# A change to a kernel

A Trainium2 kernel in raw Bass. Each change is traced through the code before it is run; then its result is given, and at the end why.

## The inputs

From the reference program:

~~~python
kernel_name = 'mk_adj_resnorm_d4_adj_r2_9ef161'
~~~

The reference program's inputs, by name, type and shape:

~~~text
x: float32 [64, 128, 384]
adj: float32 [64, 128, 128]
L0_gnn_W_left: float32 [384, 384]
L0_gnn_b_left: float32 [384]
L0_gnn_W_self: float32 [384, 384]
L0_gnn_b_self: float32 [384]
L0_gnn_W_right: float32 [384, 384]
L0_gnn_b_right: float32 [384]
L0_gnn_gamma: float32 [384]
L0_gnn_beta: float32 [384]
L1_gnn_Wq: float32 [384, 384]
L1_gnn_Wk: float32 [384, 384]
L1_gnn_Wv: float32 [384, 384]
L1_gnn_bv: float32 [384]
L1_gnn_Wo: float32 [384, 384]
L1_gnn_bo: float32 [384]
L2_gnn_W_left: float32 [2, 384, 384]
L2_gnn_W_right: float32 [2, 384, 384]
L2_gnn_W_lin: float32 [2, 384, 384]
L2_gnn_b_lin: float32 [2, 384]
L2_gnn_ln_a: float32 [2, 384]
L2_gnn_ln_b: float32 [2, 384]
L3_gnn_Wl: float32 [2, 384, 384]
L3_gnn_bl: float32 [2, 384]
L3_gnn_Ws: float32 [2, 384, 384]
L3_gnn_bs: float32 [2, 384]
L3_gnn_Wr: float32 [2, 384, 384]
L3_gnn_br: float32 [2, 384]
L3_gnn_ln_w: float32 [2, 384]
L3_gnn_ln_b: float32 [2, 384]
~~~

## The kernel

This version passes the check below. Parts that the changes do not touch are left out, as marked.

~~~python
import concourse.bass as bass
from concourse import mybir
from contextlib import ExitStack
G, N, D = 64, 128, 384
KT = D // 128
U = 4
HEADS, HEAD = 12, 32
HV = HEAD + 1
NB = 13
LO_ROW = 32
NG = 11
fp32 = mybir.dt.float32
# ... lines 13 to 19 left out
def is_live(K, c):
    return not isinstance(K, int) or 0 <= 2 * K + c < G
def steps(eng, body, tail, head=1):
    for c in range(-head, 2 * U):
        body(0, c)
    with eng.Fori(U, LAST - U // 2 + 1, U // 2) as K:
        for c in range(U):
            body(K, c)
    for c in range(U + tail):
        body(LAST, c)
# ... lines 30 to 32 left out
        core = Core(nc, ctx, x_in, adj_in, w_in, bias_in, gain_in)
        digcn(core, 0, x_in, x_in, scratch[0], bias=0, gain=0, closing=True)
        attention(core, 1, scratch[0], scratch[1])
        exp_gnn(core, 2, scratch[1], None, scratch[2], gain=2, bias=5)
        exp_gnn(core, 3, scratch[2], scratch[1], scratch[3], gain=4, bias=6)
        digcn(core, 4, scratch[3], None, scratch[4], bias=7, gain=6, closing=False)
        digcn(core, 5, scratch[4], scratch[3], out, bias=10, gain=8, closing=True)
WEIGHTS = [(0, 3), (3, 4), (7, 3), (10, 3), (13, 3), (16, 3)]
class Core:
    def __init__(self, nc, ctx, x_in, adj_in, w_in, bias_in, gain_in):
        self.nc, self.ctx, self.sems, self.phases_with = nc, ctx, {}, {}
        self.adj_in, self.w_in, self.bias_in, self.gain_in = adj_in, w_in, bias_in, gain_in
        self.ident = self.sb("ident", [128, 128])
# ... lines 46 to 55 left out
        self.banks = [ctx.enter_context(nc.psum_tensor(f"bank{i}", [128, 512], fp32)) for i in range(8)]
    def scalar(self, k):
        return self.scalars[:, k:k + 1]
    def sb(self, name, shape, dt=fp32):
        return self.ctx.enter_context(self.nc.sbuf_tensor(name, shape, dt))
# ... lines 61 to 74 left out
    def split_hi(self, act, n, m):
        act.wait_ge(self.sem(f"w_loaded{m}"), 16 * self.uses(n, m))
        act.activation(self.w_hi[:, n % 2, m], self.w_raw[:, m], ACT.Copy).then_inc(self.sem(f"w_hi{m}"), 1)
    def split_lo(self, pool, n, m):
        pool.wait_ge(self.sem(f"w_hi{m}"), self.uses(n, m))
        pool.tensor_tensor(self.w_lo[:, n % 2, m], self.w_raw[:, m],
                           self.w_hi[:, n % 2, m].bitcast(fp32), ALU.subtract).then_inc(self.sem(f"w_lo{m}"), 1)
# ... lines 82 to 84 left out
FIRST, OTHERS = slice(0, 3), slice(3, NB)
def bias_hi(core, act, raw, rows):
    act.wait_ge(core.sem("bias_clear"), 1 if rows is FIRST else 2)
    for p in (0, LO_ROW):
        act.activation(core.bias[p:p + 1, rows], raw[p:p + 1, rows], ACT.Copy).then_inc(core.sem("bias_hi"), 1)
def bias_lo(core, dve, raw, rows):
    dve.wait_ge(core.sem("bias_hi"), 2 if rows is FIRST else 4)
    p = slice(LO_ROW, LO_ROW + 1)
    dve.tensor_tensor(core.bias[p, rows], raw[p, rows], core.bias[p, rows].bitcast(fp32), ALU.subtract)\
# ... lines 94 to 98 left out
def setup_gpsimd(core, pool):
    s = core.sem
    for t in (core.ident, core.upper, core.lower, core.lowtri):
        pool.memset(t[:, :], 0.0 if t is core.ident else 1.0).then_inc(s("consts"), 1)
    pool.wait_ge(s("consts"), 4)
    for t, op, fill in ((core.ident, ALU.not_equal, 1.0), (core.lowtri, ALU.is_ge, 0.0), (core.lower, ALU.is_gt, 0.0)):
# ... lines 105 to 116 left out
def setup_vector(core, dve, raw):
    for rows in (FIRST, OTHERS):
        dve.memset(core.bias[:, rows].bitcast(fp32), 0.0).then_inc(core.sem("bias_clear"), 1)
# ... lines 120 to 123 left out
class Phase:
    def __init__(self, core, n):
        self.core, self.n, self.used = core, n, set()
# ... lines 127 to 134 left out
    def upto(self, name, K, c, per=1, extra=0):
        if isinstance(K, int):
            c = min(c, G - 1 - 2 * K)
        count = K * (2 * per) + (self.base(name) + c + 1) * per + extra
        return max(count, 0) if isinstance(K, int) else count
    def pairs(self, name, K, c, per=1, extra=0):
        if isinstance(K, int):
            c = min(c, G - 1 - 2 * K)
        count = K * per + (self.base(name) // 2 + c // 2 + 1) * per + extra
        return max(count, 0) if isinstance(K, int) else count
    def moved(self, name, K, c, slots, per):
        count = K * (2 * per // slots) + (self.base(f"{name}{c % slots}") // slots + c // slots + 1) * per
        return max(count, 0) if isinstance(K, int) else count
def mm3(pe, out, lhs, rhs, first, last):
    pe.matmul(out, lhs[0], rhs[0], start=first, stop=False)
    pe.matmul(out, lhs[0], rhs[1], start=False, stop=False)
    return pe.matmul(out, lhs[1], rhs[0], start=False, stop=last)
def tile_of(dram, K, c):
# ... lines 153 to 158 stand in the diff
    S, T, B = ph.sem, ph.upto, ph.moved
    temper = float(D) ** -0.5
    wh, wl = core.w_hi[:, n % 2], core.w_lo[:, n % 2]
    bT, bS, bL, bR, bH, bE, bC = (core.banks[i] for i in range(7))
    with ExitStack() as lc:
        sb = lambda name, shape, dt=fp32: lc.enter_context(nc.sbuf_tensor(f"{name}_{n}", shape, dt))
# ... lines 165 to 167 left out
        xT = [sb(f"xT{i}", [128, 2, KT, N], fp32r) for i in "hl"]
        xT32 = sb("xT32", [128, 2, KT, N])
# ... lines 170 to 183 left out
        MX, NM, ES, DS, RS, RI, DG = range(7)
# ... lines 185 to 188 left out
        with nc.Block() as block:
            @block.sync
            def _(sp):
                if n == 0:
                    setup_sync(core, sp, bias_raw)
                result, event = (o, "o") if closing else (y, "y")
                def body(K, c):
                    if is_live(K, c - 4):
# ... lines 197 to 205 stand in the diff
                        sp.dma_start(adj[:, sl], tile_of(core.adj_in, K, c + 2)).then_inc(S(f"adjacency{sl}"), 16)
                    if isinstance(K, int) and K == 0 and c == 0:
                        if n == 0:
                            sp.dma_start(core.gain[:, :, :], core.gain_in.unsqueeze(0).to_broadcast([128, NG, D]))\
                                .then_inc(core.sem("gain_loaded"), 16)
                        if n + 1 < len(WEIGHTS):
                            core.load_weights(sp, n + 1)
                    if closing and is_live(K, c + 1):
                        sp.wait_ge(S("y"), T("y", K, c + 1 - U))
                        sl = (c + 1) % U
                        sp.dma_start(res[:, sl], tile_of(res_src, K, c + 1)).then_inc(S(f"residual{sl}"), 16)
                steps(sp, body, 4, head=3)
# ... lines 218 to 220 left out
            def _(pe):
                pe.wait_ge(core.sem("consts"), 8 + len(SCALARS))
                def project(K, bank, m, c):
# ... lines 224 to 228 left out
                    for kt in range(KT):
                        last = mm3(pe, bank[:, 0:D], [v[:, c % 2, kt] for v in xT],
                                   [wh[:, m, kt], wl[:, m, kt]], False, kt == KT - 1)
                    return last
                def body(K, c):
                    if is_live(K, c):
                        pe.wait_ge(S("xT32"), T("xT32", K, c))
                        pe.wait_ge(S("exp"), T("exp", K, c - 1))
                        for kt in range(KT):
                            last = pe.matmul(bS[:, 0:N], xT32[:, c % 2, kt], xT32[:, c % 2, kt],
                                             start=kt == 0, stop=kt == KT - 1)
                        last.then_inc(S("scores"), 1)
                        pe.wait_ge(S("xT_lo"), T("xT_lo", K, c))
                        pe.wait_ge(S("hL_lo"), T("hL_lo", K, c - 1))
                        project(K, bL, 0, c).then_inc(S("hL_ps"), 1)
                    if is_live(K, c - 1):
                        pe.wait_ge(S("delta"), T("delta", K, c - 1))
                        pe.wait_ge(S("eT"), T("eT", K, c - 2))
                        pe.transpose(bE[:, 0:N], delta[:, (c - 1) % 2], core.ident[:, :]).then_inc(S("eT_ps"), 1)
# ... lines 248 to 261 stand in the diff
                    if is_live(K, c - 1):
                        pe.wait_ge(S("eT_lo"), T("eT_lo", K, c - 1))
                        pe.wait_ge(S("hL_lo"), T("hL_lo", K, c - 1))
                        pe.wait_ge(S("hR_lo"), T("hR_lo", K, c - 1))
                        pe.wait_ge(S("z"), T("z", K, c - 2))
                        mm3(pe, bC[:, 0:D], [v[:, 0] for v in eTs], [v[:, (c - 1) % 2] for v in hL], True, False)
                        mm3(pe, bC[:, 0:D], [v[:, 1] for v in eTs], [v[:, (c - 1) % 2] for v in hR], False, True)\
                            .then_inc(S("ctx"), 1)
                steps(pe, body, 1)
            @block.scalar
            def _(act):
                if n == 0:
                    setup_scalar(core, act, bias_raw)
                def body(K, c):
# ... lines 276 to 278 left out
                    if is_live(K, c):
# ... lines 280 to 283 left out
                        act.activation(hL[0][:, c % 2], bL[:, 0:D], ACT.Copy).then_inc(S("hL_hi"), 1)
                    if is_live(K, c - 2):
                        act.wait_ge(S("nmr"), T("nmr", K, c - 2))
                        act.activation(t[:, (c - 2) % 2], z[:, (c - 2) % 2], ACT.Identity, bias=col(c - 2, NMR),
                                       scale=col(c - 2, RSTD)).then_inc(S("t"), 1)
                    if is_live(K, c - 1):
                        act.wait_ge(S("eT"), T("eT", K, c - 1))
                        act.activation(eTs[0][:, :, :], eT[:, :, :], ACT.Copy).then_inc(S("eT_hi"), 1)
                    if is_live(K, c):
# ... lines 293 to 301 stand in the diff
                        act.activation(o[:, (c - 3) % 2], y[:, (c - 3) % 2], ACT.Identity, bias=col(c - 3, NMR2),
                                       scale=col(c - 3, RSTD2)).then_inc(S("o"), 1)
                    if is_live(K, c):
                        act.wait_ge(S("self_ps"), T("self_ps", K, c))
                        act.wait_ge(S("diag"), T("diag", K, c))
                        act.wait_ge(S("z"), T("z", K, c - 2))
                        act.activation(selfp[:, c % 2], bH[:, 0:D], ACT.Copy, scale=col(c, DG)).then_inc(S("self"), 1)
                steps(act, body, 3)
            @block.gpsimd
            def _(pool):
                if n == 0:
                    setup_gpsimd(core, pool)
                def body(K, c):
# ... lines 315 to 320 left out
                    if is_live(K, c - 3) and closing:
                        pool.wait_ge(S("agg2"), T("agg2", K, c - 3))
                        pool.tensor_tensor(col(c - 3, VE2), col(c - 3, AG2 + 1), core.scalar(EPS_OUTER), ALU.add).then_inc(S("veps2"), 1)
                        pool.wait_ge(S("veps2"), T("veps2", K, c - 3))
                        pool.tensor_tensor(col(c - 3, RSTD2), col(c - 3, VE2), core.scalar(INV_SQRT), ALU.pow).then_inc(S("rstd2"), 1)
                    if is_live(K, c - 1):
# ... lines 327 to 332 stand in the diff
                        tt = t[:, (c - 2) % 2]
                        pool.tensor_tensor(tt, tt, core.gain[:, gain], ALU.mult).then_inc(S("gained"), 1)
                        pool.wait_ge(S("gained"), T("gained", K, c - 2))
                        pool.tensor_tensor(tt, tt, core.gain[:, gain + 1], ALU.add).then_inc(S("shifted"), 1)
                steps(pool, body, 3)
            @block.vector
            def _(dve):
                if n == 0:
                    setup_vector(core, dve, bias_raw)
                def body(K, c):
# ... lines 343 to 349 left out
                    if is_live(K, c):
                        dve.wait_ge(S("scores"), T("scores", K, c))
# ... lines 352 to 362 left out
                    if is_live(K, c - 3):
                        dve.wait_ge(S("shifted"), T("shifted", K, c - 3))
                        if closing:
                            dve.wait_ge(S(f"residual{(c - 3) % U}"), B("residual", K, c - 3, U, 16))
                            dve.scalar_tensor_tensor(y[:, (c - 3) % 2], t[:, (c - 3) % 2], 0.0, res[:, (c - 3) % U],
                                                     op0=ALU.max, op1=ALU.add).then_inc(S("y"), 1)
                        else:
                            dve.wait_ge(S(f"stored{(c - 5) % 2}"), B("stored", K, c - 5, 2, 16))
                            dve.tensor_scalar(y[:, (c - 3) % 2], t[:, (c - 3) % 2], 0.0, None, ALU.max).then_inc(S("y"), 1)
                    if is_live(K, c):
                        dve.wait_ge(S("exp"), T("exp", K, c))
                        dve.wait_ge(S(f"adjacency{c % U}"), B("adjacency", K, c, U, 16))
# ... lines 375 to 395 left out
                    if is_live(K, c):
                        dve.wait_ge(S("hL_hi"), T("hL_hi", K, c))
                        dve.tensor_tensor(hL[1][:, c % 2], bL[:, 0:D], hL[0][:, c % 2].bitcast(fp32),
                                          ALU.subtract).then_inc(S("hL_lo"), 1)
# ... lines 400 to 404 left out
                    if is_live(K, c):
                        dve.wait_ge(S("rinv"), T("rinv", K, c))
                        dve.tensor_tensor_reduce(out=dscr[:, :], in0=delta[:, c % 2], in1=core.ident[:, :],
                                                 scale=col(c, RI), scalar=0.0, op0=ALU.mult, op1=ALU.add,
                                                 accum_out=col(c, DG)).then_inc(S("diag"), 1)
                    if is_live(K, c - 3) and closing:
                        dve.wait_ge(S("rstd2"), T("rstd2", K, c - 3))
                        dve.scalar_tensor_tensor(col(c - 3, NMR2), col(c - 3, AG2), -1.0, col(c - 3, RSTD2), op0=ALU.mult,
                                                 op1=ALU.mult).then_inc(S("nmr2"), 1)
                    if is_live(K, c):
# ... lines 415 to 425 stand in the diff
    ph = Phase(core, n)
    S, T, P2, B = ph.sem, ph.upto, ph.pairs, ph.moved
    temper = float(D) ** -0.5
    wh, wl = core.w_hi[:, n % 2], core.w_lo[:, n % 2]
    bG, (bT, bH, bU, bA, bC) = core.banks[0:3], core.banks[3:8]
    GP = 2 * KT
    with ExitStack() as lc:
        sb = lambda name, shape, dt=fp32: lc.enter_context(nc.sbuf_tensor(f"{name}_{n}", shape, dt))
        x = sb("x", [128, U, D])
# ... lines 435 to 440 stand in the diff
        mask = sb("mask", [128, 2, 2, N])
        w = sb("w", [128, 2, N])
        u = sb("u", [128, N])
        e = sb("e", [128, N])
        ea = sb("ea", [128, N])
        eTs = [sb(f"eT{i}", [128, 2, N], fp32r) for i in "hl"]
# ... lines 447 to 454 left out
        def xT_of(c):
            return [v[:, c // 2 % 2, :, c % 2] for v in xT]
        def tiles(bank):
            return bank[:, 0:D].rearrange("p (a b) -> p a b", a=KT)
        def chunk(v, j):
            return v[:, 2 * j:2 * j + 2].rearrange("p a b c -> p (a b c)")
        with nc.Block() as block:
            @block.sync
            def _(sp):
                if n + 1 < len(WEIGHTS):
                    core.load_weights(sp, n + 1)
                result, event = (o, "o") if closing else (y, "y")
                def body(K, c):
                    if is_live(K, c - 4):
# ... lines 469 to 477 stand in the diff
                        sl = (c + 3) % U
                        sp.dma_start(adj[:, sl], tile_of(core.adj_in, K, c + 3)).then_inc(S(f"adjacency{sl}"), 16)
                    if closing and is_live(K, c + 1):
                        sp.wait_ge(S("y"), T("y", K, c + 1 - U))
                        sl = (c + 1) % U
                        sp.dma_start(res[:, sl], tile_of(res_src, K, c + 1)).then_inc(S(f"residual{sl}"), 16)
                steps(sp, body, 4, head=4)
# ... lines 485 to 487 left out
            def _(pe):
# ... lines 489 to 491 left out
                def pair_product(K, c, j):
                    pe.wait_ge(S("g_lo"), P2("g_lo", K, c - 2, per=KT, extra=j - 2))
                    for k in (2 * j, 2 * j + 1):
                        cols = slice(k % KT * 128, (k % KT + 1) * 128)
                        for kt in range(KT):
                            last = mm3(pe, bG[j][:, k % 2 * 2 * N:(k % 2 + 1) * 2 * N],
                                       [wh[:, k // KT, kt, cols], wl[:, k // KT, kt, cols]],
                                       [v[:, c // 2 % 2, kt].rearrange("p a b -> p (a b)") for v in xT],
                                       kt == 0, kt == KT - 1)
                    last.then_inc(S("g_ps"), 1)
                def body(K, c):
                    if c % 2 == 0 and is_live(K, c):
                        pe.wait_ge(S("xT_lo"), T("xT_lo", K, c + 1))
# ... lines 505 to 516 left out
                    if is_live(K, c):
                        xh, xl = xT_of(c)
                        pe.wait_ge(S("h_lo"), T("h_lo", K, c - 1))
                        pe.matmul(bH[:, 0:D], core.ones[:, :], core.bias[:, bias], start=True, stop=False)
                        for kt in range(KT):
                            last = mm3(pe, bH[:, 0:D], [xh[:, kt], xl[:, kt]], [wh[:, 2, kt], wl[:, 2, kt]],
                                       False, kt == KT - 1)
                        last.then_inc(S("h_ps"), 1)
                        pe.wait_ge(S("g_lo"), P2("g_lo", K, c, per=KT))
                        pe.wait_ge(S("w"), T("w", K, c - 1))
                        for kt in range(KT):
                            last = mm3(pe, bU[:, 0:2 * N].rearrange("p (a b) -> p a b", a=2), [xh[:, kt], xl[:, kt]],
                                       [v[:, kt::KT, c % 2] for v in g], kt == 0, kt == KT - 1)
                        last.then_inc(S("u_ps"), 1)
                    if is_live(K, c + 1):
# ... lines 532 to 544 stand in the diff
                def g_hi(K, c, j):
                    if is_live(K, c):
                        act.wait_ge(S("g_ps"), P2("g_ps", K, c, per=KT, extra=j - 2))
                        act.activation(chunk(g[0], j), bG[j][:, :], ACT.Copy).then_inc(S("g_hi"), 1)
                def h_hi(K, c):
                    if is_live(K, c):
                        act.wait_ge(S("h_ps"), T("h_ps", K, c))
                        act.activation(h[0][:, c % 2, 0:D], bH[:, 0:D], ACT.Copy).then_inc(S("h_hi"), 1)
                def body(K, c):
# ... lines 554 to 561 left out
                    if is_live(K, c - 1):
                        act.wait_ge(S("ea"), T("ea", K, c - 1))
                        act.activation(eTs[0][:, (c - 1) % 2], ea[:, :], ACT.Copy).then_inc(S("eT_hi"), 1)
# ... lines 565 to 568 left out
                        act.wait_ge(S("nq"), T("nq", K, c - 2))
                        act.activation(t[:, c % 2], bC[:, 0:D], ACT.Identity, bias=col(c, NQ), scale=col(c, Q))\
                            .then_inc(S("t"), 1)
                    if c % 2 == 1:
                        h_hi(K, c)
                    if is_live(K, c + 1):
# ... lines 575 to 582 stand in the diff
                        act.activation(o[:, (c - 3) % 2], y[:, (c - 3) % 2], ACT.Identity, bias=col(c - 3, NMR2),
                                       scale=col(c - 3, RSTD2)).then_inc(S("o"), 1)
                steps(act, body, 3, head=3)
            @block.gpsimd
            def _(pool):
                def body(K, c):
                    core.next_split(pool, core.split_lo, n, K, c)
                    if is_live(K, c):
                        pool.wait_ge(S(f"adjacency{c % U}"), B("adjacency", K, c, U, 16))
                        pool.wait_ge(S("w"), T("w", K, c - 2))
                        pool.tensor_tensor(mask[:, c % 2, 1], adj[:, c % U], core.upper[:, :], ALU.mult).then_inc(S("mask_r"), 1)
                        pool.wait_ge(S("adjT"), T("adjT", K, c))
                        pool.tensor_tensor(mask[:, c % 2, 0], adjT[:, c % 2], core.lowtri[:, :], ALU.mult).then_inc(S("mask_l"), 1)
                    if is_live(K, c - 2):
                        pool.wait_ge(S("agg"), T("agg", K, c - 2))
# ... lines 598 to 603 stand in the diff
                    if is_live(K, c - 3) and closing:
                        pool.wait_ge(S("agg2"), T("agg2", K, c - 3))
                        pool.tensor_tensor(col(c - 3, VE2), col(c - 3, AG2 + 1), core.scalar(EPS_OUTER), ALU.add).then_inc(S("veps2"), 1)
                        pool.wait_ge(S("veps2"), T("veps2", K, c - 3))
                        pool.tensor_tensor(col(c - 3, RSTD2), col(c - 3, VE2), core.scalar(INV_SQRT), ALU.pow).then_inc(S("rstd2"), 1)
                    if is_live(K, c - 2):
                        pool.wait_ge(S("t"), T("t", K, c - 2))
                        tt = t[:, c % 2]
# ... lines 612 to 618 stand in the diff
                def masked(K, c):
                    if is_live(K, c - 1):
                        dve.wait_ge(S("exp"), T("exp", K, c - 1))
                        dve.wait_ge(S("adjT"), T("adjT", K, c - 1))
                        dve.wait_ge(S("eT_lo"), T("eT_lo", K, c - 2))
                        dve.tensor_tensor(ea[:, :], e[:, :], adjT[:, (c - 1) % 2], ALU.mult).then_inc(S("ea"), 1)
# ... lines 625 to 633 left out
                def g_lo(K, c, j):
                    dve.wait_ge(S("g_hi"), P2("g_hi", K, c, per=KT, extra=j - 2))
                    dve.tensor_tensor(chunk(g[1], j), bG[j][:, :], chunk(g[0], j).bitcast(fp32),
                                      ALU.subtract).then_inc(S("g_lo"), 1)
                def body(K, c):
                    if is_live(K, c - 1):
                        dve.wait_ge(S("u_ps"), T("u_ps", K, c - 1))
# ... lines 641 to 651 left out
                    if is_live(K, c - 3):
                        dve.wait_ge(S("shifted"), T("shifted", K, c - 3))
                        if closing:
                            dve.wait_ge(S(f"residual{(c - 3) % U}"), B("residual", K, c - 3, U, 16))
                            dve.scalar_tensor_tensor(y[:, (c - 3) % 2], t[:, (c - 3) % 2], 0.0, res[:, (c - 3) % U],
                                                     op0=ALU.max, op1=ALU.add).then_inc(S("y"), 1)
                        else:
                            dve.wait_ge(S(f"stored{(c - 5) % 2}"), B("stored", K, c - 5, 2, 16))
# ... lines 660 to 689 left out
                    if is_live(K, c):
                        dve.wait_ge(S("h_hi"), T("h_hi", K, c))
                        dve.tensor_tensor(h[1][:, c % 2, 0:D], bH[:, 0:D], h[0][:, c % 2, 0:D].bitcast(fp32),
                                          ALU.subtract).then_inc(S("h_lo"), 1)
                    if is_live(K, c - 3) and closing:
                        dve.wait_ge(S("rstd2"), T("rstd2", K, c - 3))
# ... lines 696 to 704 stand in the diff
    ph = Phase(core, n)
    S, T, B = ph.sem, ph.upto, ph.moved
    scale = float(D) ** -0.5
    R = 128 // HEAD
    wh, wl = core.w_hi[:, n % 2], core.w_lo[:, n % 2]
    banks = core.banks
    eT_banks = banks[4:7]
    bOT, bV, bT, bY = banks[4:8]
    with ExitStack() as lc:
        sb = lambda name, shape, dt=fp32: lc.enter_context(nc.sbuf_tensor(f"{name}_{n}", shape, dt))
        x = sb("x", [128, U, D])
# ... lines 716 to 721 stand in the diff
        e = sb("e", [128, 2, HEADS, N])
        eT = sb("eT", [128, HEADS, N])
        half = sb("half", [128, HEADS, N // 2])
        quarter = sb("quarter", [128, HEADS, N // 4])
        oT = [sb(f"oT{i}", [128, KT, N], fp32r) for i in "hl"]
        y = sb("y", [128, 2, D])
        o = sb("o", [128, 2, D])
        hs = sb("hs", [128, 2, 6, HEADS])
        NM, SUM, ES, RI, EX, RK = range(6)
# ... lines 731 to 734 left out
        def xT_of(c):
            return [t[:, c // 2 % 2, :, c % 2] for t in xT]
        def tiles(bank):
            return bank[:, 0:D].rearrange("p (a b) -> p a b", a=KT)
# ... lines 739 to 743 left out
        with nc.Block() as block:
            @block.sync
            def _(sp):
                core.load_weights(sp, n + 1)
                def body(K, c):
                    if is_live(K, c - 5):
# ... lines 750 to 758 stand in the diff
                        sp.dma_start(adj[:, sl], tile_of(core.adj_in, K, c + 2)).then_inc(S(f"adjacency{sl}"), 16)
                    if is_live(K, c - 1):
                        sp.wait_ge(S("y"), T("y", K, c - 3))
                        sl = (c - 1) % 2
                        sp.dma_start(res[:, sl], tile_of(src, K, c - 1)).then_inc(S(f"resin{sl}"), 16)
                steps(sp, body, 5, head=4)
# ... lines 765 to 767 left out
            def _(pe):
                for m in range(4):
                    pe.wait_ge(core.sem(f"w_lo{m}"), core.uses(n, m))
                def scores(K, c):
                    pe.wait_ge(S("qk"), T("qk", K, c + 1, per=2))
                    pe.wait_ge(S("a_parts"), T("a_parts", K, c - 1, per=R))
                    for ct in range(KT):
                        for r in range(R):
                            rows = slice(r * HEAD, (r + 1) * HEAD)
                            last = pe.matmul(banks[r][:, ct * N:(ct + 1) * N], qk[rows, c // 2 % 2, ct, c % 2],
                                             qk[rows, c // 2 % 2, KT + ct, c % 2], start=True, stop=True)
                    last.then_inc(S("scores"), 1)
                def output_product(K, c):
                    pe.wait_ge(S("oT_lo"), T("oT_lo", K, c))
                    pe.wait_ge(S("y"), T("y", K, c - 1))
                    for kt in range(KT):
                        last = mm3(pe, bY[:, 0:D], [t[:, kt] for t in oT], [wh[:, 3, kt], wl[:, 3, kt]],
                                   kt == 0, kt == KT - 1)
                    last.then_inc(S("y_ps"), 1)
                def transpose_weights(K, c):
                    for b in range(KT):
                        pe.wait_ge(S("norm_parts"), T("norm_parts", K, c, per=R, extra=b - 2))
                        if b == 0:
# ... lines 791 to 798 stand in the diff
                def half_qk(K, c):
                    pe.wait_ge(S("xT_lo"), T("xT_lo", K, later(c)))
                    pe.wait_ge(S("qk"), T("qk", K, c - 1, per=2))
                    for k in range(KT):
                        if k != 1:
                            pe.wait_ge(S("a_parts"), T("a_parts", K, c - 2, per=R, extra=-3 if k == 0 else -2))
                        m, cols = c % 2, slice(k * 128, (k + 1) * 128)
                        for kt in range(KT):
                            last = mm3(pe, banks[k // 2][:, k % 2 * 2 * N:(k % 2 + 1) * 2 * N],
                                       [wh[:, m, kt, cols], wl[:, m, kt, cols]],
                                       [t[:, c // 2 % 2, kt].rearrange("p a b -> p (a b)") for t in xT],
                                       kt == 0, kt == KT - 1)
                        if k != 0:
                            last.then_inc(S("qk_ps"), 1)
                def values(K, c):
                    pe.wait_ge(S("eT_parts"), T("eT_parts", K, c - 1, per=KT, extra=-1))
                    pe.wait_ge(S("xT_lo"), T("xT_lo", K, c))
                    pe.matmul(bV[:, 0:D], core.ones[:, :], core.bias[:, 3], start=True, stop=False)
                    for kt in range(KT):
                        last = mm3(pe, bV[:, 0:D], [t[:, kt] for t in xT_of(c)], [wh[:, 2, kt], wl[:, 2, kt]],
                                   False, kt == KT - 1)
                    last.then_inc(S("v_ps"), 1)
                def weighted_values(K, c):
                    pe.wait_ge(S("eT_parts"), T("eT_parts", K, c, per=KT))
                    pe.wait_ge(S("v"), T("v", K, c))
                    for ct in range(KT):
                        for r in range(R):
                            head = R * ct + r
                            last = pe.matmul(bOT[r * HEAD:(r + 1) * HEAD, ct * N:(ct + 1) * N],
# ... lines 828 to 840 stand in the diff
                    if is_live(K, c - 2):
                        output_product(K, c - 2)
                    if is_live(K, c - 1):
                        transpose_weights(K, c - 1)
                    if is_live(K, c + 2):
                        half_qk(K, c + 2)
                    if is_live(K, c):
# ... lines 848 to 856 stand in the diff
                    act.wait_ge(S("max_parts"), T("max_parts", K, c, per=R, extra=r - 3))
                    for i in range(KT * r, KT * (r + 1)):
                        last = act.activation(e[:, c % 2, i], a[:, i], ACT.Exp, bias=hs[:, c % 2, NM, i:i + 1],
                                              accum_out=hs[:, c % 2, ES, i:i + 1])
                    last.then_inc(S("exp_parts"), 1)
                def body(K, c):
                    core.next_split(act, core.split_hi, n, K, c)
                    if is_live(K, c - 1):
                        act.wait_ge(S("v_ps"), T("v_ps", K, c - 1))
                        act.activation(v[:, (c - 1) % 2], bV[:, 0:D], ACT.Copy).then_inc(S("v"), 1)
                    if is_live(K, c - 2):
# ... lines 868 to 875 stand in the diff
                    if is_live(K, c - 1):
                        for b in range(KT):
                            act.wait_ge(S("eT_ps_parts"), T("eT_ps_parts", K, c - 1, per=KT, extra=b - 2))
                            act.activation(eT[:, 4 * b:4 * b + 4], eT_banks[b][:, :].rearrange("p (a b) -> p a b", a=4),
                                           ACT.Copy).then_inc(S("eT_parts"), 1)
                    if is_live(K, c):
                        exp_part(K, c, 2)
                        exp_part(K, c, 3)
                    if is_live(K, c + 2):
                        act.wait_ge(S("qk_ps"), T("qk_ps", K, c + 2, per=2, extra=-1))
                        act.activation(qk_blocks(c + 2, 0, 2), banks[0][:, :], ACT.Copy).then_inc(S("qk"), 1)
                        act.wait_ge(S("qk_ps"), T("qk_ps", K, c + 2, per=2))
                        act.activation(qk_blocks(c + 2, 2, 1), banks[1][:, 0:2 * N], ACT.Copy).then_inc(S("qk"), 1)
                steps(act, body, 4, head=4)
            @block.gpsimd
            def _(pool):
                def body(K, c):
                    core.next_split(pool, core.split_lo, n, K, c)
                    if is_live(K, c - 1):
                        m = hs[:, (c - 1) % 2]
                        pool.wait_ge(S("rkeep"), T("rkeep", K, c - 1))
                        for r in range(R):
                            part = slice(KT * r, KT * (r + 1))
                            ee = e[:, (c - 1) % 2, part]
                            pool.tensor_tensor(ee, ee, m[:, RK, part].unsqueeze(2).to_broadcast([128, KT, N]), ALU.mult)\
                                .then_inc(S("norm_parts"), 1)
                    if is_live(K, c - 3):
                        pool.wait_ge(S("nmr2"), T("nmr2", K, c - 3))
                        pool.wait_ge(S(f"stored{(c - 5) % 2}"), B("stored", K, c - 5, 2, 16))
                    if is_live(K, c - 2):
                        pool.wait_ge(S(f"resin{c % 2}"), B("resin", K, c - 2, 2, 16))
# ... lines 907 to 911 left out
                    if is_live(K, c):
                        pool.wait_ge(S("a_parts"), T("a_parts", K, c, per=R))
# ... lines 914 to 922 left out
                steps(pool, body, 4)
            @block.vector
            def _(dve):
                def body(K, c):
                    if is_live(K, c - 2):
                        dve.wait_ge(S("oT_hi"), T("oT_hi", K, c - 2))
                        dve.tensor_tensor(oT[1][:, :, :], tiles(bOT), oT[0][:, :, :].bitcast(fp32),
# ... lines 930 to 936 stand in the diff
                        dve.wait_ge(S(f"adjacency{c % U}"), B("adjacency", K, c, U, 16))
                        dve.wait_ge(S("exp_parts"), T("exp_parts", K, c - 1, per=R))
                        dve.wait_ge(S("half"), T("half", K, c - 1))
                        for r in range(R):
                            part = slice(KT * r, KT * (r + 1))
                            dve.scalar_tensor_tensor(a[:, part], tiles(banks[r]), scale,
                                                     adj[:, c % U].unsqueeze(1).to_broadcast([128, KT, N]),
                                                     op0=ALU.mult, op1=ALU.add).then_inc(S("a_parts"), 1)
                            dve.wait_ge(S("a_parts"), T("a_parts", K, c, per=R, extra=r - 3))
                            dve.tensor_reduce(hs[:, c % 2, NM, part], a[:, part], AX.X, ALU.max, negate=True)\
# ... lines 947 to 961 left out
                    if is_live(K, c):
                        dve.wait_ge(S("exp_parts"), T("exp_parts", K, c, per=R))
                        dve.reciprocal(m[:, RI], m[:, ES]).then_inc(S("rinv"), 1)
                        dve.wait_ge(S("sum"), T("sum", K, c))
                        dve.tensor_tensor(m[:, EX], m[:, SUM], m[:, NM], ALU.logical_or).then_inc(S("extreme"), 1)
                        dve.wait_ge(S("extreme"), T("extreme", K, c))
                        dve.wait_ge(S("rinv"), T("rinv", K, c))
                        dve.scalar_tensor_tensor(m[:, RK], m[:, EX], 0.0, m[:, RI], op0=ALU.not_equal, op1=ALU.mult)\
                            .then_inc(S("rkeep"), 1)
                    if is_live(K, c - 2):
# ... lines 972 to 977 stand in the diff
    import concourse.bacc as _bacc
    from concourse import mybir as _mybir
    from concourse.bass_utils import run_bass_kernel_spmd as _run
    i = {k: _np.ascontiguousarray(v) for k, v in inputs.items()}
    mats = [i["L0_gnn_W_left"].T, i["L0_gnn_W_self"].T, i["L0_gnn_W_right"].T,
# ... lines 983 to 988 left out
    rows = [i["L0_gnn_b_left"], i["L0_gnn_b_self"], i["L0_gnn_b_right"], i["L1_gnn_bv"], i["L1_gnn_bo"],
            i["L2_gnn_b_lin"][0], i["L2_gnn_b_lin"][1]]
    for l in range(2):
        rows += [i["L3_gnn_bl"][l], i["L3_gnn_bs"][l], i["L3_gnn_br"][l]]
# ... lines 993 to 998 left out
    arrays = {"x": i["x"], "adj": i["adj"], "weights": w, "bias_rows": _np.stack(rows), "gain_rows": _np.stack(gains)}
# ... lines 1000 to 1006 left out
~~~

## The check

Each version is built for the chip and then run in the instruction-level simulator with its race detector on. The run must end, and the outputs must be finite and agree with the reference within bounds. A version can fail by a data race, a semaphore race, a deadlock, NaN or inf, wrong values, a read of memory that it has not written, or a refusal by the build. The simulator fills memory that was never written with NaN and refuses most reads of bytes that still belong to an earlier tile.

## Change 1, to the kernel above

~~~diff
--- before.py
+++ after.py
@@ -153,6 +153,11 @@
     if isinstance(K, int):
         return dram[2 * K + c]
     return dram[bass.ds(K * 2 + c, 1)].rearrange("a p d -> (a p) d")
+def load_blocks(sp, x, dram, K, c, landed):
+    graph = tile_of(dram, K, c)
+    for k in range(KT):
+        part = graph[:, k * 128:(k + 1) * 128].rearrange("(a i) (b j) -> b i a j", a=4, b=4)
+        sp.dma_start(x[:, k * 128:(k + 1) * 128].rearrange("(b i) (a j) -> b i a j", b=4, a=4), part).then_inc(landed, 16)
 def digcn(core, n, x_src, res_src, dst, bias, gain, closing):
     nc = core.nc
     ph = Phase(core, n)
@@ -197,9 +202,9 @@
                         sp.wait_ge(S(event), T(event, K, c - 4))
                         sp.dma_start(tile_of(dst, K, c - 4), result[:, c % 2]).then_inc(S(f"stored{c % 2}"), 16)
                     if is_live(K, c + 3):
-                        sp.wait_ge(S("xT_ps"), T("xT_ps", K, c + 3 - U))
+                        sp.wait_ge(S("xT32"), T("xT32", K, c + 3 - U))
                         sl = (c + 3) % U
-                        sp.dma_start(x[:, sl], tile_of(x_src, K, c + 3)).then_inc(S(f"loaded{sl}"), 16)
+                        load_blocks(sp, x[:, sl], x_src, K, c + 3, S(f"loaded{sl}"))
                     if is_live(K, c + 2):
                         sp.wait_ge(S("delta"), T("delta", K, c + 2 - U))
                         sl = (c + 2) % U
@@ -248,14 +253,6 @@
                     if is_live(K, c):
                         pe.wait_ge(S("hR_lo"), T("hR_lo", K, c - 1))
                         project(K, bR, 2, c).then_inc(S("hR_ps"), 1)
-                    if is_live(K, c + 1):
-                        pe.wait_ge(S(f"loaded{(c + 1) % U}"), B("loaded", K, c + 1, U, 16))
-                        pe.wait_ge(S("xT_lo"), T("xT_lo", K, c))
-                        pe.wait_ge(S("xT32"), T("xT32", K, c))
-                        for kt in range(KT):
-                            last = pe.transpose(bT[:, kt * N:(kt + 1) * N], x[:, (c + 1) % U, kt * 128:(kt + 1) * 128],
-                                                core.ident[:, :])
-                        last.then_inc(S("xT_ps"), 1)
                     if is_live(K, c):
                         pe.wait_ge(S("self"), T("self", K, c - 1))
                         project(K, bH, 1, c).then_inc(S("self_ps"), 1)
@@ -293,9 +290,9 @@
                         act.wait_ge(S("hR_ps"), T("hR_ps", K, c))
                         act.activation(hR[0][:, c % 2], bR[:, 0:D], ACT.Copy).then_inc(S("hR_hi"), 1)
                     if is_live(K, c + 1):
-                        act.wait_ge(S("xT_ps"), T("xT_ps", K, c + 1))
-                        act.activation(xT[0][:, (c + 1) % 2], bT[:, 0:D], ACT.Copy).then_inc(S("xT_hi"), 1)
-                        act.activation(xT32[:, (c + 1) % 2], bT[:, 0:D], ACT.Copy).then_inc(S("xT32"), 1)
+                        act.wait_ge(S("xT32"), T("xT32", K, c + 1))
+                        act.wait_ge(S("self_ps"), T("self_ps", K, c - 1))
+                        act.activation(xT[0][:, (c + 1) % 2], xT32[:, (c + 1) % 2], ACT.Copy).then_inc(S("xT_hi"), 1)
                     if is_live(K, c - 3) and closing:
                         act.wait_ge(S("nmr2"), T("nmr2", K, c - 3))
                         act.wait_ge(S(f"stored{(c - 5) % 2}"), B("stored", K, c - 5, 2, 16))
@@ -327,6 +324,10 @@
                         pool.wait_ge(S("eT_hi"), T("eT_hi", K, c - 1))
                         pool.tensor_tensor(eTs[1][:, :, :], eT[:, :, :], eTs[0][:, :, :].bitcast(fp32),
                                            ALU.subtract).then_inc(S("eT_lo"), 1)
+                    if is_live(K, c + 1):
+                        pool.wait_ge(S("xT_hi"), T("xT_hi", K, c + 1))
+                        pool.tensor_tensor(xT[1][:, (c + 1) % 2], xT32[:, (c + 1) % 2], xT[0][:, (c + 1) % 2].bitcast(fp32),
+                                           ALU.subtract).then_inc(S("xT_lo"), 1)
                     if is_live(K, c - 2):
                         pool.wait_ge(S("t"), T("t", K, c - 2))
                         pool.wait_ge(core.sem("gain_loaded"), 16)
@@ -415,11 +416,12 @@
                         dve.wait_ge(S("hR_hi"), T("hR_hi", K, c))
                         dve.tensor_tensor(hR[1][:, c % 2], bR[:, 0:D], hR[0][:, c % 2].bitcast(fp32),
                                           ALU.subtract).then_inc(S("hR_lo"), 1)
-                    if is_live(K, c + 1):
-                        dve.wait_ge(S("xT32"), T("xT32", K, c + 1))
-                        dve.tensor_tensor(xT[1][:, (c + 1) % 2], bT[:, 0:D], xT[0][:, (c + 1) % 2].bitcast(fp32),
-                                          ALU.subtract).then_inc(S("xT_lo"), 1)
-                steps(dve, body, 3)
+                    if is_live(K, c + 2):
+                        dve.wait_ge(S(f"loaded{(c + 2) % U}"), B("loaded", K, c + 2, U, 16 * KT))
+                        dve.wait_ge(S("scores"), T("scores", K, c))
+                        dve.wait_ge(S("xT_lo"), T("xT_lo", K, c))
+                        dve.transpose(xT32[:, c % 2].rearrange("p a b -> p (a b)"), x[:, (c + 2) % U]).then_inc(S("xT32"), 1)
+                steps(dve, body, 3, head=2)
 def exp_gnn(core, n, x_src, res_src, dst, gain, bias):
     nc = core.nc
     closing = res_src is not None
@@ -435,6 +437,7 @@
         res = sb("res", [128, U, D]) if closing else None
         adj = sb("adj", [128, U, N])
         xT = [sb(f"xT{i}", [128, 2, KT, 2, N], fp32r) for i in "hl"]
+        xT32 = sb("xT32", [128, KT, N])
         g = [sb(f"g{i}", [128, GP, 2, N], fp32r) for i in "hl"]
         h = [sb(f"h{i}", [128, 2, D + 2], fp32r) for i in "hl"]
         adjT = sb("adjT", [128, 2, N])
@@ -469,9 +472,9 @@
                         sp.wait_ge(S(event), T(event, K, c - 4))
                         sp.dma_start(tile_of(dst, K, c - 4), result[:, c % 2]).then_inc(S(f"stored{c % 2}"), 16)
                     if is_live(K, c + 4):
-                        sp.wait_ge(S("xT_ps"), T("xT_ps", K, c + 4 - U))
+                        sp.wait_ge(S("xT32"), T("xT32", K, c + 4 - U))
                         sl = (c + 4) % U
-                        sp.dma_start(x[:, sl], tile_of(x_src, K, c + 4)).then_inc(S(f"loaded{sl}"), 16)
+                        load_blocks(sp, x[:, sl], x_src, K, c + 4, S(f"loaded{sl}"))
                     if is_live(K, c + 3):
                         sp.wait_ge(S("mask_r"), T("mask_r", K, c + 3 - U))
                         sp.wait_ge(S("adjT_ps"), T("adjT_ps", K, c + 3 - U))
@@ -532,13 +535,6 @@
                         pe.wait_ge(S(f"adjacency{(c + 1) % U}"), B("adjacency", K, c + 1, U, 16))
                         pe.wait_ge(S("adjT"), T("adjT", K, c))
                         pe.transpose(bA[:, 0:N], adj[:, (c + 1) % U], core.ident[:, :]).then_inc(S("adjT_ps"), 1)
-                    if is_live(K, c + 3):
-                        pe.wait_ge(S(f"loaded{(c + 3) % U}"), B("loaded", K, c + 3, U, 16))
-                        pe.wait_ge(S("xT_lo"), T("xT_lo", K, c + 2))
-                        for kt in range(KT):
-                            last = pe.transpose(bT[:, kt * N:(kt + 1) * N], x[:, (c + 3) % U, kt * 128:(kt + 1) * 128],
-                                                core.ident[:, :])
-                        last.then_inc(S("xT_ps"), 1)
                 steps(pe, body, 2, head=3)
             @block.scalar
             def _(act):
@@ -575,8 +571,9 @@
                         act.wait_ge(S("adjT_ps"), T("adjT_ps", K, c + 1))
                         act.activation(adjT[:, (c + 1) % 2], bA[:, 0:N], ACT.Copy).then_inc(S("adjT"), 1)
                     if is_live(K, c + 3):
-                        act.wait_ge(S("xT_ps"), T("xT_ps", K, c + 3))
-                        act.activation(xT_of(c + 3)[0], tiles(bT), ACT.Copy).then_inc(S("xT_hi"), 1)
+                        act.wait_ge(S("xT32"), T("xT32", K, c + 3))
+                        act.wait_ge(S("u_ps"), T("u_ps", K, c - 1))
+                        act.activation(xT_of(c + 3)[0], xT32[:, :, :], ACT.Copy).then_inc(S("xT_hi"), 1)
                     if is_live(K, c - 3) and closing:
                         act.wait_ge(S("nmr2"), T("nmr2", K, c - 3))
                         act.wait_ge(S(f"stored{(c - 5) % 2}"), B("stored", K, c - 5, 2, 16))
@@ -598,6 +595,10 @@
                         pool.tensor_tensor(col(c, VE), col(c, AG + 1), core.scalar(UNBIASED), ALU.mult).then_inc(S("var1"), 1)
                         pool.wait_ge(S("var1"), T("var1", K, c - 2))
                         pool.tensor_tensor(col(c, SD), col(c, VE), core.scalar(SQRT), ALU.pow).then_inc(S("sigma"), 1)
+                    if is_live(K, c + 3):
+                        pool.wait_ge(S("xT_hi"), T("xT_hi", K, c + 3))
+                        pool.tensor_tensor(xT_of(c + 3)[1], xT32[:, :, :], xT_of(c + 3)[0].bitcast(fp32), ALU.subtract)\
+                            .then_inc(S("xT_lo"), 1)
                     if is_live(K, c - 1):
                         pool.wait_ge(S("eT_hi"), T("eT_hi", K, c - 1))
                         pool.tensor_tensor(eTs[1][:, (c - 1) % 2], ea[:, :], eTs[0][:, (c - 1) % 2].bitcast(fp32), ALU.subtract).then_inc(S("eT_lo"), 1)
@@ -612,7 +613,7 @@
                         pool.tensor_tensor(tt, tt, core.gain[:, gain], ALU.mult).then_inc(S("gained"), 1)
                         pool.wait_ge(S("gained"), T("gained", K, c - 2))
                         pool.tensor_tensor(tt, tt, core.gain[:, gain + 1], ALU.add).then_inc(S("shifted"), 1)
-                steps(pool, body, 3, head=2)
+                steps(pool, body, 3, head=3)
             @block.vector
             def _(dve):
                 dve.memset(h[0][:, :, D:D + 2].bitcast(fp32), 1.0).then_inc(core.sem("ones_columns"), 1)
@@ -696,9 +697,9 @@
                         dve.scalar_tensor_tensor(col(c - 3, NMR2), col(c - 3, AG2), -1.0, col(c - 3, RSTD2), op0=ALU.mult,
                                                  op1=ALU.mult).then_inc(S("nmr2"), 1)
                     if is_live(K, c + 3):
-                        dve.wait_ge(S("xT_hi"), T("xT_hi", K, c + 3))
-                        dve.tensor_tensor(xT_of(c + 3)[1], tiles(bT), xT_of(c + 3)[0].bitcast(fp32), ALU.subtract)\
-                            .then_inc(S("xT_lo"), 1)
+                        dve.wait_ge(S(f"loaded{(c + 3) % U}"), B("loaded", K, c + 3, U, 16 * KT))
+                        dve.wait_ge(S("xT_lo"), T("xT_lo", K, c + 2))
+                        dve.transpose(xT32[:, :, :].rearrange("p a b -> p (a b)"), x[:, (c + 3) % U]).then_inc(S("xT32"), 1)
                 steps(dve, body, 3, head=3)
 def attention(core, n, src, dst):
     nc = core.nc
@@ -716,6 +717,7 @@
         res = sb("res", [128, 2, D])
         adj = sb("adj", [128, U, N])
         xT = [sb(f"xT{i}", [128, 2, KT, 2, N], fp32r) for i in "hl"]
+        xT32 = sb("xT32", [128, KT, N])
         qk = sb("qk", [128, 2, 2 * KT, 2, N])
         v = sb("v", [128, 2, D])
         a = sb("a", [128, HEADS, N])
@@ -750,9 +752,9 @@
                         sp.wait_ge(S("o"), T("o", K, c - 5))
                         sp.dma_start(tile_of(dst, K, c - 5), o[:, (c - 5) % 2]).then_inc(S(f"stored{(c - 5) % 2}"), 16)
                     if is_live(K, c + 4):
-                        sp.wait_ge(S("xT_ps"), T("xT_ps", K, c + 4 - U))
+                        sp.wait_ge(S("xT32"), T("xT32", K, c + 4 - U))
                         sl = (c + 4) % U
-                        sp.dma_start(x[:, sl], tile_of(src, K, c + 4)).then_inc(S(f"loaded{sl}"), 16)
+                        load_blocks(sp, x[:, sl], src, K, c + 4, S(f"loaded{sl}"))
                     if is_live(K, c + 2):
                         sp.wait_ge(S("a_parts"), T("a_parts", K, c + 2 - U, per=R))
                         sl = (c + 2) % U
@@ -791,8 +793,6 @@
                             pe.wait_ge(S("oT_lo"), T("oT_lo", K, c - 1))
                         if b == 1:
                             pe.wait_ge(S("v"), T("v", K, c))
-                        if b == 2:
-                            pe.wait_ge(S("xT_lo"), T("xT_lo", K, c + 4))
                         for i in range(4):
                             last = pe.transpose(eT_banks[b][:, i * N:(i + 1) * N], e[:, c % 2, 4 * b + i], core.ident[:, :])
                         last.then_inc(S("eT_ps_parts"), 1)
@@ -828,13 +828,6 @@
                                              v[:, c % 2, head * HEAD:(head + 1) * HEAD], eT[:, KT * r + ct],
                                              start=True, stop=True)
                     last.then_inc(S("oT_ps"), 1)
-                def transpose_x(K, c):
-                    pe.wait_ge(S(f"loaded{c % U}"), B("loaded", K, c, U, 16))
-                    pe.wait_ge(S("eT_parts"), T("eT_parts", K, c - 5, per=KT))
-                    pe.wait_ge(S("xT_lo"), T("xT_lo", K, c - 1))
-                    for kt in range(KT):
-                        last = pe.transpose(bT[:, kt * N:(kt + 1) * N], x[:, c % U, kt * 128:(kt + 1) * 128], core.ident[:, :])
-                    last.then_inc(S("xT_ps"), 1)
                 def body(K, c):
                     if is_live(K, c):
                         scores(K, c)
@@ -848,9 +841,7 @@
                         values(K, c)
                     if is_live(K, c - 1):
                         weighted_values(K, c - 1)
-                    if is_live(K, c + 4):
-                        transpose_x(K, c + 4)
-                steps(pe, body, 2, head=4)
+                steps(pe, body, 2, head=2)
             @block.scalar
             def _(act):
                 def exp_part(K, c, r):
@@ -868,8 +859,9 @@
                         act.wait_ge(S("oT_ps"), T("oT_ps", K, c - 2))
                         act.activation(oT[0][:, :, :], tiles(bOT), ACT.Copy).then_inc(S("oT_hi"), 1)
                     if is_live(K, c + 3):
-                        act.wait_ge(S("xT_ps"), T("xT_ps", K, c + 3))
-                        act.activation(xT_of(c + 3)[0], tiles(bT), ACT.Copy).then_inc(S("xT_hi"), 1)
+                        act.wait_ge(S("xT32"), T("xT32", K, c + 3))
+                        act.wait_ge(S("v_ps"), T("v_ps", K, c - 1))
+                        act.activation(xT_of(c + 3)[0], xT32[:, :, :], ACT.Copy).then_inc(S("xT_hi"), 1)
                     if is_live(K, c):
                         exp_part(K, c, 0)
                         exp_part(K, c, 1)
@@ -930,7 +922,7 @@
                                           ALU.subtract).then_inc(S("oT_lo"), 1)
                     if is_live(K, c + 3):
                         dve.wait_ge(S("xT_hi"), T("xT_hi", K, c + 3))
-                        dve.tensor_tensor(xT_of(c + 3)[1], tiles(bT), xT_of(c + 3)[0].bitcast(fp32), ALU.subtract)\
+                        dve.tensor_tensor(xT_of(c + 3)[1], xT32[:, :, :], xT_of(c + 3)[0].bitcast(fp32), ALU.subtract)\
                             .then_inc(S("xT_lo"), 1)
                     if is_live(K, c):
                         dve.wait_ge(S("scores"), T("scores", K, c))
@@ -972,6 +964,10 @@
                         dve.wait_ge(S("rstd2"), T("rstd2", K, c - 2))
                         dve.scalar_tensor_tensor(col(c, NMR2), col(c, AG2), -1.0, col(c, RSTD2), op0=ALU.mult,
                                                  op1=ALU.mult).then_inc(S("nmr2"), 1)
+                    if is_live(K, c + 4):
+                        dve.wait_ge(S(f"loaded{c % U}"), B("loaded", K, c + 4, U, 16 * KT))
+                        dve.wait_ge(S("xT_lo"), T("xT_lo", K, c + 3))
+                        dve.transpose(xT32[:, :, :].rearrange("p a b -> p (a b)"), x[:, c % U]).then_inc(S("xT32"), 1)
                 steps(dve, body, 4, head=4)
 def kernel(**inputs):
     import numpy as _np
~~~

### Trace

1. The diff, hunk by hunk.
   - Adds `load_blocks`: three DMAs per graph, with 32x32 blocks swapped between DRAM and `x`, each adding 16 to `loaded{sl}`.
   - digcn sync: the refill of `x` waits on `xT32`.
   - digcn PE: the transposes into bT (bank 0) go, with their waits on `loaded`, `xT_lo` and `xT32`.
   - digcn ACT: `xT[0]` is now read from `xT32`, after waits on `xT32` and `self_ps`.
   - digcn Pool: now makes `xT_lo`.
   - digcn DVE: `dve.transpose` makes `xT32` for c+2, head 2.
   - exp_gnn: a single `xT32` buffer of 1536 bytes; sync uses `load_blocks`; PE transposes removed; ACT waits on `xT32` and `u_ps`; Pool makes `xT_lo(c+3)` between `sigma` and `eT_lo`, head 3; DVE transposes graph c+3 at the end of its body.
   - attention: a single `xT32`; sync the same; `transpose_x` and its waits removed, PE head 2; ACT waits on `xT32` and `v_ps`; DVE keeps `xT_lo` and transposes c+4 last.

2. Is the value right? `load_blocks` puts graph[(a i),(b j)] at x[(b i),(a j)]. The Trainium skill on the Vector engine says its transpose works on independent 32x32 blocks. So xT32[b i, a j] = x[b j, a i] = graph[a j, b i], for each of the three 128-column chunks. That is the full transpose.

3. Is the DMA pattern sound? The SBUF side is viewed as `b i a j`, steps of 32 rows, 1 row, 32 elements, 1 element. The Trainium skill on DMA warns that a non-leading dim stepping whole partitions builds and runs but mis-addresses on the chip. The DRAM side (32, D, 32·D, 1) does not merge. Whether the simulator follows this cannot be read from the printed lines. It stays a risk for values.

4. Counts on `loaded{sl}`: per = 48, so `moved` gives K*(96//4) = 24K. K moves by 2 per four graphs, so one slot use is 48 = three DMAs of 16. Graph 0 waits for 48, graph 4 for 96, graph 8 (K=4, c=0) for 96+48 = 144. The refill waits on `xT32` of the old graph, which already waited for the full 48, so only one slot use is in flight. The counts agree.

5. digcn hazards. DVE overwrites `xT32[:, c % 2]` (graph c) for graph c+2 after `scores(c)` and `xT_lo(c)`. The readers were PE scores, ACT hi and Pool lo, and `xT_lo` follows `xT_hi`. ACT overwrites the `xT[0]` slot of graph c-1 after `self_ps(c-1)`, the last of the three projections. PE reads after its kept waits on `xT32(c)` and `xT_lo(c)`.

6. digcn progress. First trip: sync at c=-3 loads graph 0, DVE at c=-2 makes xT32(0) (waits on scores and xT_lo clamp to 0), ACT and Pool at c=-1 make hi and lo, PE at c=0 computes scores. In the middle, Pool's `xT_lo(c+1)` needs `xT32(c+1)`, from DVE body c-1. Pool's `rstd2(c-3)` stands before that block. DVE's wait on `rstd2(c-3)` therefore cannot be held by the body-c transpose. At LAST, c=1 makes the last transpose (graph 63). No cycle here.

7. attention. At body c, DVE `xT_lo(c+3)` waits for ACT `xT_hi(c+3)`, which needs `xT32(c+3)` from the end of DVE body c-1, and `v_ps(c-1)` from PE body c-1. The `xT` slot of c+3 held c-1, last read by `values(c-1)`. The half_qk products of that pair were issued earlier on the same queue, and matmuls complete in order. The removed `b == 2` wait guarded bank 6 while bT held x transposes; nothing x-related writes it now. DVE at c=-4 transposes graph 0 and PE at c=-2 runs half_qk(0). This closes.

8. exp_gnn hazards. The single `xT32` is rewritten after `xT_lo(c+2)`, which follows both readers. ACT overwrites the xT slot of graph c-1 after `u_ps(c-1)`. That product waits for all g chunks of its pair, so the pair products are done as well. No data race.

9. exp_gnn progress, Pool body c in order: masks(c); `sigma(c-2)`; `xT_lo(c+3)` behind `pool.wait_ge(S("xT_hi"), T("xT_hi", K, c + 3))`; `eT_lo(c-1)`; then, if closing, `rstd2(c-3)`; then `shifted(c-2)`. Does anything needed for `xT_hi(c+3)` depend on the later items of that body?
   - PE: steps with tail 2 show its ctx product is for c-2, whose `eT_lo` came in Pool body c-1. The exact lines are left out.
   - `masked` on DVE waits for `eT_lo(c-2)`, body c-1.
   - y(c-3) on DVE waits for `shifted(c-3)`, body c-1.
   - DVE nmr2: `dve.wait_ge(S("rstd2"), T("rstd2", K, c - 3))`, which comes from Pool body c, after `xT_lo(c+3)`.

10. Following the last one. The closing exp_gnn is phase 3 (`res_src` is scratch[1]). Take K=0, c=3, with phase bases removed:
   - Pool, body 3: waits for `xT_hi` >= 7 (graph 6) before reaching the rstd2 block of graph 0.
   - ACT, body 3: `xT_hi` for graph 6 waits for `xT32` >= 7.
   - DVE, body 3: the seventh transpose stands after `dve.wait_ge(S("rstd2"), ...)`, which needs `rstd2` >= 1.
   - `rstd2` number 1 is issued only by Pool, body 3, behind its `xT_hi` wait.

   Bodies c=-3 to 2 give only six transposes, graphs 0 to 5. In bodies before c=3, `is_live(0, c-3)` is false, so rstd2 cannot have been issued early. Pool → ACT → DVE → Pool is closed.

11. Did the old order avoid it? DVE formerly waited for `xT_hi(c+3)` last, fed by a PE transpose, and Pool had no xT block. Pool then reached `rstd2` freely. The cycle is new, and comes from the block's place ahead of `rstd2`, unlike digcn, where it is behind and a body looser.

12. Phase 2 is not closing, so it has neither rstd2 nor nmr2 and the cycle is absent there. Phases 0 to 2 should drain.

13. Weighing. The cycle at graph 6 of phase 3 depends on no timing; it is met on every schedule, before outputs could be compared. The four-dim DMA view is the lesser risk: a refusal would come earlier, wrong values would be seen only if the run ended. The forecast is a deadlock among Pool, ACT and DVE in the closing exp_gnn phase.

Verdict before the run: it deadlocks (chance of passing: 4 in 100).

### Result

The version was refused by the build.

~~~text
AssertionError: Cannot rearrange SBTensorHandle or PSumTensorHandle across different partitions
  line 222, in _: steps(sp, body, 4, head=3)
  line 24, in steps: body(0, c)
  line 207, in body: load_blocks(sp, x[:, sl], x_src, K, c + 3, S(f"loaded{sl}"))
  line 160, in load_blocks: sp.dma_start(x[:, k * 128:(k + 1) * 128].rearrange("(b i) (a j) -> b i a j", b=4, a=4), part).then_inc(landed, 16)
~~~

## Trying a fix

The message refuses the SBUF side at line 160, reached from digcn's sync body at line 207. `rearrange("(b i) (a j) -> b i a j", b=4, a=4)` splits the 128 partitions of `x` into two dims, and an SBUF view must keep its partitions in dim 0. Step 3 doubted this view, but expected bad values at most. `load_blocks` set it off, so all three phase kinds share the fault. The repair here takes one DMA per 32-partition block, with every load counted in full: KT * 4 = 12 DMAs add 192, so the three `loaded` waits need that count. Splitting by chunk too keeps each side to three dims. Behind this stands the cycle of step 10: Pool's `xT_lo(c+3)` precedes `rstd2(c-3)`. It moves behind that block, as in digcn.

~~~diff
--- before.py
+++ after.py
@@ -157,6 +157,8 @@
     graph = tile_of(dram, K, c)
     for k in range(KT):
-        part = graph[:, k * 128:(k + 1) * 128].rearrange("(a i) (b j) -> b i a j", a=4, b=4)
-        sp.dma_start(x[:, k * 128:(k + 1) * 128].rearrange("(b i) (a j) -> b i a j", b=4, a=4), part).then_inc(landed, 16)
+        for b in range(4):
+            part = graph[:, k * 128 + b * 32:k * 128 + (b + 1) * 32].rearrange("(a i) j -> i a j", a=4)
+            block = x[b * 32:(b + 1) * 32, k * 128:(k + 1) * 128].rearrange("i (a j) -> i a j", a=4)
+            sp.dma_start(block, part).then_inc(landed, 16)
 def digcn(core, n, x_src, res_src, dst, bias, gain, closing):
     nc = core.nc
@@ -418,5 +420,5 @@
                                           ALU.subtract).then_inc(S("hR_lo"), 1)
                     if is_live(K, c + 2):
-                        dve.wait_ge(S(f"loaded{(c + 2) % U}"), B("loaded", K, c + 2, U, 16 * KT))
+                        dve.wait_ge(S(f"loaded{(c + 2) % U}"), B("loaded", K, c + 2, U, 16 * KT * 4))
                         dve.wait_ge(S("scores"), T("scores", K, c))
                         dve.wait_ge(S("xT_lo"), T("xT_lo", K, c))
@@ -596,16 +598,16 @@
                         pool.wait_ge(S("var1"), T("var1", K, c - 2))
                         pool.tensor_tensor(col(c, SD), col(c, VE), core.scalar(SQRT), ALU.pow).then_inc(S("sigma"), 1)
+                    if is_live(K, c - 1):
+                        pool.wait_ge(S("eT_hi"), T("eT_hi", K, c - 1))
+                        pool.tensor_tensor(eTs[1][:, (c - 1) % 2], ea[:, :], eTs[0][:, (c - 1) % 2].bitcast(fp32), ALU.subtract).then_inc(S("eT_lo"), 1)
+                    if is_live(K, c - 3) and closing:
+                        pool.wait_ge(S("agg2"), T("agg2", K, c - 3))
+                        pool.tensor_tensor(col(c - 3, VE2), col(c - 3, AG2 + 1), core.scalar(EPS_OUTER), ALU.add).then_inc(S("veps2"), 1)
+                        pool.wait_ge(S("veps2"), T("veps2", K, c - 3))
+                        pool.tensor_tensor(col(c - 3, RSTD2), col(c - 3, VE2), core.scalar(INV_SQRT), ALU.pow).then_inc(S("rstd2"), 1)
                     if is_live(K, c + 3):
                         pool.wait_ge(S("xT_hi"), T("xT_hi", K, c + 3))
                         pool.tensor_tensor(xT_of(c + 3)[1], xT32[:, :, :], xT_of(c + 3)[0].bitcast(fp32), ALU.subtract)\
                             .then_inc(S("xT_lo"), 1)
-                    if is_live(K, c - 1):
-                        pool.wait_ge(S("eT_hi"), T("eT_hi", K, c - 1))
-                        pool.tensor_tensor(eTs[1][:, (c - 1) % 2], ea[:, :], eTs[0][:, (c - 1) % 2].bitcast(fp32), ALU.subtract).then_inc(S("eT_lo"), 1)
-                    if is_live(K, c - 3) and closing:
-                        pool.wait_ge(S("agg2"), T("agg2", K, c - 3))
-                        pool.tensor_tensor(col(c - 3, VE2), col(c - 3, AG2 + 1), core.scalar(EPS_OUTER), ALU.add).then_inc(S("veps2"), 1)
-                        pool.wait_ge(S("veps2"), T("veps2", K, c - 3))
-                        pool.tensor_tensor(col(c - 3, RSTD2), col(c - 3, VE2), core.scalar(INV_SQRT), ALU.pow).then_inc(S("rstd2"), 1)
                     if is_live(K, c - 2):
                         pool.wait_ge(S("t"), T("t", K, c - 2))
@@ -698,5 +700,5 @@
                                                  op1=ALU.mult).then_inc(S("nmr2"), 1)
                     if is_live(K, c + 3):
-                        dve.wait_ge(S(f"loaded{(c + 3) % U}"), B("loaded", K, c + 3, U, 16 * KT))
+                        dve.wait_ge(S(f"loaded{(c + 3) % U}"), B("loaded", K, c + 3, U, 16 * KT * 4))
                         dve.wait_ge(S("xT_lo"), T("xT_lo", K, c + 2))
                         dve.transpose(xT32[:, :, :].rearrange("p a b -> p (a b)"), x[:, (c + 3) % U]).then_inc(S("xT32"), 1)
@@ -966,5 +968,5 @@
                                                  op1=ALU.mult).then_inc(S("nmr2"), 1)
                     if is_live(K, c + 4):
-                        dve.wait_ge(S(f"loaded{c % U}"), B("loaded", K, c + 4, U, 16 * KT))
+                        dve.wait_ge(S(f"loaded{c % U}"), B("loaded", K, c + 4, U, 16 * KT * 4))
                         dve.wait_ge(S("xT_lo"), T("xT_lo", K, c + 3))
                         dve.transpose(xT32[:, :, :].rearrange("p a b -> p (a b)"), x[:, c % U]).then_inc(S("xT32"), 1)
~~~

Each SBUF view now keeps its 32 partitions in dim 0, and both sides share the shape 32, 4, 32. A slot use adds 192 and each wait asks for 192, reaching 18432 if counts run on over six phases. Pool now issues `rstd2(c-3)` before it waits for `xT_hi(c+3)`, which opens the cycle of step 10. Left are a limit on semaphore values, the form of `dve.transpose` for 128 by 384, and an order in left-out lines. A pass is likelier than not. Chance of passing: 69 in 100.

The patched version passed the check.

The pass confirms that the block-wise views build, that 192 per load agrees with the three waits, and that the patched order ends; it was not run on a chip. The fault is cured for the check, at the price of twelve DMAs per graph instead of three. No run tested the moved Pool block alone, so its need is not proven by a run.

## Why change 1 failed

The deciding rule is the builder's, taken from its message: a `rearrange` of an SBUF or PSUM handle may regroup the free dims but not split the partitions. It is applied while the sync body is traced, before any wait is simulated. Before the change the load used `x[:, sl]` whole, with no rearrange, and PE did the whole transpose, so no view had to move blocks across partitions.

On a chip. The build refuses this version, so no program exists and nothing reaches a chip.

The trace in hindsight. Step 3 went wrong. It looked at the very view that failed, but took from the Trainium skill's DMA page that an SBUF pattern stepping partitions in a non-leading dim "builds and runs". The message disagrees for this `rearrange` call. The step weighed whether b and i merge against the DRAM side, and never asked whether the view could be formed at all. The printed code gave a hint: its other SBUF and PSUM rearranges, such as `"p (a b) -> p a b"`, keep `p` whole. Step 13 noted that a refusal would come earlier, yet ranked it below the deadlock.

The cycle of steps 9 to 11 follows from the printed lines, but no run met it: the refusal came first, and the patched version does not have it. There the Pool `xT_lo` block of exp_gnn stands after `rstd2` and before the `gained` and `shifted` pair.

To carry over. When a change adds a rearranged view of an SBUF handle, check first that the partition dim stays whole, because this builder refuses a `rearrange` of such a handle that splits it. Settle that before tracing semaphores, since a build refusal is met before any deadlock in the run.
